# A change to a kernel

A Trainium2 kernel in raw Bass. Each change is traced through the code before it is run; then its result is given, and at the end why.

## The inputs

From the reference program:

~~~python
kernel_name = 'mk_adj_preln_d2_adj_r2_d7995d'
_drawn_inputs = setup_inputs
def setup_inputs(seed: int=0):
    np.random.seed(seed)
    _w = jnp.asarray
    def _rec_inputs():
        import jax
        import jax.numpy as jnp
        _gk = jax.random.key(seed)
        x = -0.0005207 + 1.001 * jax.random.normal(jax.random.fold_in(_gk, 1), (4096, 256), jnp.float32)
        _w = (1.0 + jnp.arange(4096, dtype=jnp.float32)) ** (-0.5)
        _w = _w / _w.mean()
        _pij = jnp.clip(0.00195312 * _w[:, None] * _w[None, :], 0.0, 1.0)
        _a = jax.random.uniform(jax.random.fold_in(_gk, 2), (4096, 4096)) < _pij
        _af = _a.astype(jnp.float32)
        adj = _af
        return (x, adj)
    x, adj = _rec_inputs()
    def _L0_gnn_setup():
        import jax, jax.numpy as jnp
        import numpy as np
        ALPHA = 0.2
        NEG_INF = -1000000000000.0
        key = jax.random.key(seed)
        k1, k2, k3, k4, k5 = jax.random.split(key, 5)
        N, F = (2048, 256)
        inp = jax.random.normal(k1, (N, F), dtype=jnp.float32)
        adj = jax.random.randint(k2, (N, N), 0, 2).astype(jnp.float32)
        W = jax.random.normal(k3, (F, F), dtype=jnp.float32) * (1.414 / np.sqrt(F))
        a = jax.random.normal(k4, (2 * F, 1), dtype=jnp.float32) * 0.05
        wtrans = jax.random.normal(k5, (2 * F, F), dtype=jnp.float32) * (1.414 / np.sqrt(1.5 * F))
        return {'inp': inp, 'adj': adj, 'W': W, 'a': a, 'wtrans': wtrans}
    _L0_gnn_all = _L0_gnn_setup()
    _L0_gnn_in = {k: v for k, v in _L0_gnn_all.items() if k in ('W', 'a', 'wtrans')}
    del _L0_gnn_all
    def _L1_gnn_setup():
        import jax, jax.numpy as jnp
        import numpy as np
        N = 4096
        D = 256
        L = 2
        NEG_SLOPE = 0.01
        def _gat_layer(x, W, adj):
            proj = x @ W
            Wh, Ws = jnp.split(proj, 2, axis=-1)
            scores = Wh @ Ws.T
            a = jax.nn.softmax(scores, axis=-1) * adj
            out = a @ Wh
            out = out + x
            return jax.nn.leaky_relu(out, NEG_SLOPE)
        key = jax.random.key(seed)
        k1, k2, k3 = jax.random.split(key, 3)
        inputs = jax.random.normal(k1, (N, D), dtype=jnp.float32)
        adj = jax.random.randint(k2, (N, N), 0, 2).astype(jnp.float32)
        W_stack = jax.random.normal(k3, (L, D, 2 * D), dtype=jnp.float32) * (1.0 / np.sqrt(D))
        return {'inputs': inputs, 'adj': adj, 'W_stack': W_stack}
    _L1_gnn_all = _L1_gnn_setup()
    _L1_gnn_in = {k: v for k, v in _L1_gnn_all.items() if k in ('W_stack',)}
    del _L1_gnn_all
    return {'x': x, 'adj': adj, 'L0_gnn_W': _L0_gnn_in['W'], 'L0_gnn_a': _L0_gnn_in['a'], 'L0_gnn_wtrans': _L0_gnn_in['wtrans'], 'L1_gnn_W_stack': _L1_gnn_in['W_stack']}
def setup_inputs(seed=0):
    import zlib
    import numpy as np
    out = dict(_drawn_inputs(seed))
    spreads = {}
    factors = {'L1_gnn_W_stack': 4.747}
    for name, (base, spread) in spreads.items():
        noise = np.random.default_rng([zlib.crc32(name.encode()), seed]).standard_normal(out[name].shape)
        drawn = base * np.exp(spread * noise) if base else spread * noise
        out[name] = jnp.asarray(drawn.astype(out[name].dtype))
    for name, factor in factors.items():
        out[name] = (out[name] * factor).astype(out[name].dtype)
    return out
~~~

## The kernel

This version passes the check below. Parts that the changes do not touch are left out, as marked.

~~~python
from contextlib import ExitStack
import concourse.bass as bass
from concourse import mybir
F32 = mybir.dt.float32
F32R = mybir.dt.float32r
ALU = mybir.AluOpType
ACT = mybir.ActivationFunctionType
AX = mybir.AxisListType.X
P = 128
BANK = 512
EPS = 1e-5
SLOPE_0 = 0.2
SLOPE_1 = 0.01
PENALTY = -1e30
LOWEST = -3e38
class Memory:
    def __init__(self, nc, ctx, phase):
        self.nc, self.ctx, self.phase = nc, ctx, phase
    def sbuf(self, name, shape, dtype=F32):
        return self.ctx.enter_context(self.nc.sbuf_tensor(f"{self.phase}_{name}", shape, dtype))
    def psum(self, name, shape):
        return self.ctx.enter_context(self.nc.psum_tensor(f"{self.phase}_{name}", shape, F32))
    def sem(self, name):
        return self.ctx.enter_context(self.nc.semaphore(f"{self.phase}_{name}"))
def wait(eng, sem, count):
    if not isinstance(count, int) or count > 0:
        eng.wait_ge(sem, count)
def in_register(eng, count):
    return count if isinstance(count, int) else eng.to_reg(count)
def pairs_of_tiles(eng, tiles, peel_last, step):
# ... lines 31 to 35 left out
    for t in range(tiles - peel_last, tiles):
        step(t, t % 2, t)
def identity_matrix(pool, ident, zeroed, made):
    pool.memset(ident[:], 0.0).then_inc(zeroed, 1)
    pool.wait_ge(zeroed, 1)
    pool.affine_select(out=ident[:], in_=ident[:], compare_op=ALU.not_equal, fill=1.0, base=0,
                       pattern=[[-1, P]], channel_multiplier=1).then_inc(made, 1)
def three_products(pe, out, lhs, rhs, first, last):
    (lhs_hi, lhs_lo), (rhs_hi, rhs_lo) = lhs, rhs
    pe.matmul(out, lhs_hi, rhs_hi, start=first, stop=False)
    pe.matmul(out, lhs_hi, rhs_lo, start=False, stop=False)
    return pe.matmul(out, lhs_lo, rhs_hi, start=False, stop=last)
class LayerNorm:
    def __init__(self, mem, tiles, width):
# ... lines 50 to 61 left out
        self.normed = mem.sem("normed")
    def statistics(self, dve, row, t):
        dve.bn_stats(self.stats[:, bass.ds(t, 1), :].rearrange("p a s -> p (a s)"), row).then_inc(self.stats_ready, 1)
    def join(self, dve, part, k):
        s, mean, var, diff = self.stats, self.mean[:, part], self.var[:, part], self.diff[:, part]
        dve.wait_ge(self.stats_ready, part.stop)
        dve.tensor_tensor(mean, s[:, part, 1], s[:, part, 4], ALU.add).then_inc(self.join_step, 1)
        dve.tensor_tensor(diff, s[:, part, 1], s[:, part, 4], ALU.subtract).then_inc(self.join_step, 1)
        dve.tensor_tensor(var, s[:, part, 2], s[:, part, 5], ALU.add).then_inc(self.join_step, 1)
        dve.wait_ge(self.join_step, 6 * k + 3)
        dve.tensor_scalar(mean, mean, 0.5, None, ALU.mult).then_inc(self.join_step, 1)
        dve.tensor_tensor(diff, diff, diff, ALU.mult).then_inc(self.join_step, 1)
        dve.tensor_scalar(var, var, 1.0 / self.width, EPS, ALU.mult, ALU.add).then_inc(self.join_step, 1)
        dve.wait_ge(self.join_step, 6 * k + 6)
        dve.scalar_tensor_tensor(out=var, in0=diff, scalar=0.25, in1=var, op0=ALU.mult,
                                 op1=ALU.add).then_inc(self.variance_ready, 1)
    def deviation(self, act, part, k):
        act.wait_ge(self.variance_ready, k + 1)
        act.activation(self.var[:, part], self.var[:, part], ACT.Sqrt).then_inc(self.deviation_ready, 1)
    def affine(self, dve, part, k):
        dve.wait_ge(self.deviation_ready, k + 1)
        dve.reciprocal(self.scale[:, part], self.var[:, part]).then_inc(self.affine_step, 1)
        dve.wait_ge(self.affine_step, 2 * k + 1)
        dve.scalar_tensor_tensor(out=self.shift[:, part], in0=self.mean[:, part], scalar=-1.0,
                                 in1=self.scale[:, part], op0=ALU.mult, op1=ALU.mult).then_inc(self.affine_step, 1)
    def apply(self, act, row, t):
        act.activation(row, row, ACT.Relu, bias=self.shift[:, bass.ds(t, 1)],
                       scale=self.scale[:, bass.ds(t, 1)]).then_inc(self.normed, 1)
def first_block(nc, x, adj, W, a, wtrans, x1_dram, x1_norm):
    N, D = x.shape
    T = N // P
    KT = D // P
    PIECE = 1024
    PIECES = N // PIECE
    GROUPS = N // BANK
    TURNS = BANK // P
    RING = 4
    with ExitStack() as ctx:
        keep = Memory(nc, ctx, "l0")
        h_hi = keep.sbuf("h_hi", [P, T, D], F32R)
        h_lo = keep.sbuf("h_lo", [P, T, D], F32R)
        r_row = keep.sbuf("r_row", [P, N])
        r_row_low = keep.sbuf("r_row_low", [P, N])
        s_high = keep.sbuf("s_high", [P, T])
        ident = keep.sbuf("ident", [P, P])
        wt_hi = keep.sbuf("wt_hi", [P, 2 * KT, D], F32R)
        wt_lo = keep.sbuf("wt_lo", [P, 2 * KT, D], F32R)
        with ExitStack() as inner:
            mem = Memory(nc, inner, "l0a")
            norm = LayerNorm(mem, T, D)
            rows = mem.sbuf("rows", [P, T, D])
            w_in = mem.sbuf("w_in", [P, KT, D])
            w_turned = mem.sbuf("w_turned", [P, KT, D])
            a_in = mem.sbuf("a_in", [P, 2 * KT])
            a_wide = mem.sbuf("a_wide", [P, 2 * KT, P])
            u_row = mem.sbuf("u_row", [P, 2, D])
            ones = mem.sbuf("ones", [P, P])
            wt_in = mem.sbuf("wt_in", [P, 2 * KT, D])
            junk = mem.sbuf("junk", [P, 2, D])
            r_col = mem.sbuf("r_col", [P, T])
            diag = mem.sbuf("diag", [P, 2, TURNS, P])
            turned = mem.psum("turned", [P, KT, D])
            u_psum = mem.psum("u_psum", [P, 2, D])
            r_psum = mem.psum("r_psum", [P, 2, BANK])
            PARTS = 4
            parts = [slice(k * T // PARTS, (k + 1) * T // PARTS) for k in range(PARTS)]
            rows_in = [mem.sem(f"rows_in{k}") for k in range(PARTS)]
            weights_in = mem.sem("weights_in")
            zeroed = mem.sem("zeroed")
            ident_made = mem.sem("ident_made")
            ones_made = mem.sem("ones_made")
            w_turns = mem.sem("w_turns")
            w_copied = mem.sem("w_copied")
            a_spread = mem.sem("a_spread")
            u_ready = mem.sem("u_ready")
            u_copied = mem.sem("u_copied")
            dots_done = mem.sem("dots_done")
            h_hi_made = mem.sem("h_hi_made")
            diag_made = mem.sem("diag_made")
            r_ready = mem.sem("r_ready")
            r_copied = mem.sem("r_copied")
            r_low_copied = mem.sem("r_low_copied")
            wt_hi_made = mem.sem("wt_hi_made")
            with nc.Block() as block:
                @block.sync
                def _(sp):
                    tiled = x.rearrange("(t p) d -> p t d", p=P)
                    for k, part in enumerate(parts):
                        sp.dma_start(rows[:, part, :], tiled[:, part, :]).then_inc(rows_in[k], 16)
                @block.gpsimd
                def _(pool):
                    pool.memset(ones[:], 1.0).then_inc(ones_made, 1)
                    identity_matrix(pool, ident, zeroed, ident_made)
                    pool.wait_ge(weights_in, 48)
                    pool.tensor_copy(wt_hi[:], wt_in[:]).then_inc(wt_hi_made, 1)
                    pool.wait_ge(wt_hi_made, 1)
                    pool.tensor_tensor(wt_lo[:], wt_in[:], wt_hi[:].bitcast(F32), ALU.subtract)
                    for k, part in enumerate(parts):
                        pool.wait_ge(h_hi_made, k + 1)
                        pool.tensor_tensor(h_lo[:, part, :], rows[:, part, :], h_hi[:, part, :].bitcast(F32),
                                           ALU.subtract)
                @block.scalar
                def _(act):
                    act.dma_start(w_in[:], W.rearrange("(k p) n -> p k n", p=P)).then_inc(weights_in, 16)
                    act.dma_start(a_in[:], a.rearrange("(k p) o -> p (k o)", p=P),
                                  allow_slow_non_contiguous=True).then_inc(weights_in, 16)
                    act.dma_start(wt_in[:], wtrans.rearrange("(k p) n -> p k n", p=P)).then_inc(weights_in, 16)
                    def norm_part(k):
                        norm.deviation(act, parts[k], k)
                        act.wait_ge(norm.affine_step, 2 * k + 2)
                        with act.Fori(parts[k].start, parts[k].stop) as t:
                            norm.apply(act, rows[:, bass.ds(t, 1), :].rearrange("p a d -> p (a d)"), t)
                        act.wait_ge(norm.normed, parts[k].stop)
                        act.copy(h_hi[:, parts[k], :], rows[:, parts[k], :]).then_inc(h_hi_made, 1)
                    def diagonals(g):
                        act.wait_ge(dots_done, 2 * TURNS * (g + 1))
                        wait(act, r_ready, g - 1)
                        for k in range(TURNS):
                            act.mul(diag[:, g % 2, k, :], ident[:], r_col[:, g * TURNS + k:g * TURNS + k + 1]
                                    ).then_inc(diag_made, 1)
                    def spread(g):
                        act.wait_ge(r_ready, g + 1)
                        act.copy(r_row[:, g * BANK:(g + 1) * BANK], r_psum[:, g % 2, :]).then_inc(r_copied, 1)
                    act.wait_ge(ident_made, 1)
                    per_part = GROUPS // PARTS
                    for k in range(PARTS + 2):
                        if k < PARTS:
                            norm_part(k)
                        if k >= 2:
                            for g in range((k - 2) * per_part, (k - 1) * per_part):
                                diagonals(g)
                                if g >= 1:
                                    spread(g - 1)
                    spread(GROUPS - 1)
                @block.vector
                def _(dve):
                    dve.wait_ge(weights_in, 48)
                    dve.wait_ge(ones_made, 1)
                    for k in range(2 * KT):
                        dve.tensor_scalar(a_wide[:, k, :], ones[:], a_in[:, k:k + 1],
                                          1.0 - SLOPE_0 if k < KT else 1.0, ALU.mult, ALU.mult
                                          ).then_inc(a_spread, 1)
                    dve.wait_ge(w_turns, 1)
                    dve.tensor_copy(w_turned[:], turned[:]).then_inc(w_copied, 1)
                    def dots(t):
                        row = rows[:, bass.ds(t, 1), :].rearrange("p a d -> p (a d)")
                        dve.wait_ge(norm.normed, t + 1)
                        wait(dve, dots_done, 2 * t)
                        for k, col in ((0, s_high), (1, r_col)):
                            dve.scalar_tensor_tensor(
                                out=junk[:, k, :], in0=row, scalar=1.0, in1=u_row[:, k, :], op0=ALU.mult,
                                op1=ALU.mult, accum_out=col[:, bass.ds(t, 1)]).then_inc(dots_done, 1)
                    def low_row(g):
                        cols = slice(g * BANK, (g + 1) * BANK)
                        dve.wait_ge(r_copied, g + 1)
                        dve.tensor_scalar(r_row_low[:, cols], r_row[:, cols], SLOPE_0, None, ALU.mult)
                    per_part = GROUPS // PARTS
                    for k in range(PARTS + 2):
                        if k < PARTS:
                            dve.wait_ge(rows_in[k], 16)
                            with dve.Fori(parts[k].start, parts[k].stop) as t:
                                norm.statistics(dve, rows[:, bass.ds(t, 1), :].rearrange("p a d -> p (a d)"), t)
                            norm.join(dve, parts[k], k)
                        if 1 <= k <= PARTS:
                            norm.affine(dve, parts[k - 1], k - 1)
                        if k == 1:
                            dve.wait_ge(u_ready, 1)
                            dve.tensor_copy(u_row[:], u_psum[:]).then_inc(u_copied, 1)
                            dve.wait_ge(u_copied, 1)
                        if k >= 2:
                            first = parts[k - 2].start
                            if first == 0:
                                dots(0)
                            with dve.Fori(max(first, 1), parts[k - 2].stop) as t:
                                dots(t)
                    for g in range(GROUPS):
                        low_row(g)
                @block.tensor
                def _(pe):
                    pe.wait_ge(ident_made, 1)
                    pe.wait_ge(weights_in, 48)
                    for k in range(KT):
                        for m in range(KT):
                            last = pe.transpose(turned[:, m, k * P:(k + 1) * P], w_in[:, k, m * P:(m + 1) * P],
                                                ident[:])
                    last.then_inc(w_turns, 1)
                    pe.wait_ge(w_copied, 1)
                    pe.wait_ge(a_spread, 2 * KT)
                    for half in range(2):
                        for k in range(KT):
                            last = pe.matmul(u_psum[:, half, :], a_wide[:, half * KT + k, :], w_turned[:, k, :],
                                             start=(k == 0), stop=(k == KT - 1))
                    last.then_inc(u_ready, 1)
                    for g in range(GROUPS):
                        pe.wait_ge(diag_made, TURNS * (g + 1))
                        wait(pe, r_copied, g - 1)
                        pe.matmul(r_psum[:, g % 2, :], ones[:], diag[:, g % 2, :, :].rearrange("p k n -> p (k n)"),
                                  start=True, stop=True).then_inc(r_ready, 1)
        with ExitStack() as inner:
            mem = Memory(nc, inner, "l0b")
            adj_pieces = mem.sbuf("adj_pieces", [P, PIECES, PIECE])
            score = mem.sbuf("score", [P, PIECE])
            pos = mem.sbuf("pos", [P, N])
            neg = mem.sbuf("neg", [P, 2, N])
# ... lines 266 to 279 left out
            acc = mem.psum("acc", [P, 2, BANK])
            means_psum = mem.psum("means_psum", [P, BANK])
            new_psum = mem.psum("new_psum", [P, BANK])
            adj_in = [mem.sem(f"adj_in{q}") for q in range(PIECES)]
            penalty_ready = mem.sem("penalty_ready")
            score_ready = mem.sem("score_ready")
            pos_masked = mem.sem("pos_masked")
            neg_masked = mem.sem("neg_masked")
# ... lines 288 to 307 left out
            LAG = 3
            G2 = 2 * GROUPS
            with nc.Block() as block:
                @block.sync
                def _(sp):
                    def load(t, q, free):
                        if free is not None:
                            wait(sp, neg_masked, free)
                        sp.dma_start(adj_pieces[:, q, :], adj[bass.ds(t * P, P), q * PIECE:(q + 1) * PIECE]
                                     ).then_inc(adj_in[q], 16)
                    for q in range(PIECES):
                        load(0, q, None)
                    for q in range(PIECES):
                        load(1, q, q + 1)
                    def step(t, u, known):
                        if known is None or known < T - 2:
                            for q in range(PIECES):
                                load(t + 2, q, PIECES * (t + 1) + q + 1)
                        wait(sp, x1_ready, t)
                        sp.dma_start(x_in[:], x[bass.ds(t * P, P), :]).then_inc(x_in_sem, 16)
                        if known != 0:
                            store(t - 1, 1 - u)
                    def store(t, u):
                        sp.dma_start(x1_dram[bass.ds(t * P, P), :], x1[:, u, :]).then_inc(x1_out[u], 16)
                    pairs_of_tiles(sp, T, 2, step)
                    sp.wait_ge(x1_ready, T)
                    store(T - 1, (T - 1) % 2)
                    for u in range(2):
                        sp.wait_ge(x1_out[u], 16 * (T // 2))
                @block.gpsimd
                def _(pool):
                    with pool.Fori(16, 16 * T + 16, 16) as arrived:
                        for q in range(PIECES):
                            pool.wait_ge(adj_in[q], 16)
                            pool.wait_ge(adj_in[q], arrived)
                            pool.tensor_scalar(adj_pieces[:, q, :], adj_pieces[:, q, :], 0.0, PENALTY,
                                               ALU.is_le, ALU.mult).then_inc(penalty_ready, 1)
                @block.scalar
                def _(act):
                    def exponential(t, q, sign, u):
# ... lines 348 to 351 left out
                        act.activation(piece, piece, ACT.Exp, bias=neg_max[:, u, sign:sign + 1],
                                       accum_out=sum_parts[:, u, sign, q:q + 1]).then_inc(done, 1)
                    def split(t, s):
                        n = G2 * t + s
                        act.wait_ge(turns, n + 1)
                        wait(act, products, n - RING + 1)
                        act.copy(turned_hi[:, s % RING, :], turn_psum[:, s % RING, :]).then_inc(hi_ready, 1)
                    def mean_rows(t, sign):
                        act.wait_ge(inverse_ready, t + 1)
                        wait(act, means_turned, t)
                        act.wait_ge(products, G2 * t + GROUPS * (sign + 1))
                        act.mul(means[:, sign, :], acc[:, sign, 0:D], inverse[:, sign:sign + 1]
                                ).then_inc(means_ready, 1)
                    def means_high(t):
                        act.wait_ge(means_turned, t + 1)
                        act.copy(means_hi[:], means_psum[:]).then_inc(means_hi_ready, 1)
                    def exp_low(t):
                        act.wait_ge(new_ready, t + 1)
                        wait(act, elu_ready, t)
                        act.activation(low[:], new_psum[:, 0:D], ACT.Relu, scale=-1.0).then_inc(low_ready, 1)
                        act.wait_ge(low_ready, t + 1)
# ... lines 373 to 398 left out
                def _(dve):
                    def masked(t, k, u, known_prep=None):
                        q, kind = divmod(k, 3)
                        cols = slice(q * PIECE, (q + 1) * PIECE)
                        if kind == 0:
                            if q == 0:
                                wait(dve, neg_max_ready, t)
                            wait(dve, turns, G2 * (t - 1) + 2 * q + 2)
                            dve.wait_ge(penalty_ready, PIECES * t + q + 1)
                            wait(dve, neg_masked, PIECES * t + q)
                            dve.scalar_tensor_tensor(
                                out=score[:], in0=r_row[:, cols], scalar=s_high[:, bass.ds(t, 1)],
                                in1=r_row_low[:, cols], op0=ALU.add, op1=ALU.max).then_inc(score_ready, 1)
                        elif kind == 1:
                            dve.wait_ge(score_ready, 1)
# ... lines 414 to 417 left out
                        else:
                            dve.tensor_tensor_reduce(neg[:, u, cols], adj_pieces[:, q, :], score[:], 1.0, LOWEST,
                                                     ALU.subtract, ALU.max, max_parts[:, 1, q:q + 1]
                                                     ).then_inc(neg_masked, 1)
                    def maxima(t, u):
                        dve.wait_ge(neg_masked, PIECES * (t + 1))
                        dve.tensor_reduce(neg_max[:, u, :], max_parts[:], AX, ALU.max, negate=True
                                          ).then_inc(neg_max_ready, 1)
# ... lines 426 to 431 left out
                    def totals(t, u):
                        dve.wait_ge(pos_exp, PIECES * (t + 1))
                        dve.wait_ge(neg_exp, PIECES * (t + 1))
                        wait(dve, means_ready, 2 * t)
                        for sign in range(2):
                            dve.tensor_reduce(total[:, sign:sign + 1], sum_parts[:, u, sign, :], AX, ALU.add,
# ... lines 438 to 444 left out
                    def finish_elu(t, u):
# ... lines 446 to 448 left out
                        dve.scalar_tensor_tensor(out=x1[:, u, :], in0=new_psum[:, 0:D], scalar=0.0, in1=low[:],
                                                 op0=ALU.max, op1=ALU.add).then_inc(elu_ready, 1)
                        dve.wait_ge(elu_ready, t + 1)
                        dve.wait_ge(x_in_sem, 16 * t + 16)
# ... lines 453 to 477 left out
                def _(pe):
                    def turn(t, s, u):
                        n = G2 * t + s
                        sign, g = divmod(s, GROUPS)
                        rows, done = ((pos, pos_exp), (neg[:, u, :], neg_exp))[sign]
                        pe.wait_ge(done, PIECES * t + g * BANK // PIECE + 1)
                        wait(pe, lo_ready, n - RING + 1)
                        for k in range(TURNS):
                            col = g * BANK + k * P
                            last = pe.transpose(turn_psum[:, s % RING, k * P:(k + 1) * P], rows[:, col:col + P],
                                                ident[:])
                        last.then_inc(turns, 1)
                    def weigh(t, s):
                        n = G2 * t + s
                        sign, g = divmod(s, GROUPS)
                        pe.wait_ge(hi_ready, n + 1)
                        pe.wait_ge(lo_ready, n + 1)
                        if g == 0:
                            wait(pe, means_ready, 2 * (t - 1) + sign + 1)
                        for k in range(TURNS):
                            j = g * TURNS + k
                            cols = slice(k * P, (k + 1) * P)
                            last = three_products(
                                pe, acc[:, sign, 0:D],
                                (turned_hi[:, s % RING, cols], turned_lo[:, s % RING, cols]),
                                (h_hi[:, j, :], h_lo[:, j, :]), j == 0, j == T - 1)
                        last.then_inc(products, 1)
                    def turn_means(t):
                        pe.wait_ge(means_ready, 2 * t + 2)
                        wait(pe, means_lo_ready, t)
                        for k in range(2 * KT):
                            last = pe.transpose(means_psum[:, k * P:(k + 1) * P],
                                                means[:, k // KT, (k % KT) * P:(k % KT + 1) * P], ident[:])
                        last.then_inc(means_turned, 1)
                    def project_means(t):
                        pe.wait_ge(means_lo_ready, t + 1)
                        wait(pe, elu_ready, t)
                        for k in range(2 * KT):
                            cols = slice(k * P, (k + 1) * P)
                            last = three_products(pe, new_psum[:, 0:D], (means_hi[:, cols], means_lo[:, cols]),
                                                  (wt_hi[:, k, :], wt_lo[:, k, :]), k == 0, k == 2 * KT - 1)
                        last.then_inc(new_ready, 1)
                    def step(t, u, known):
                        for s in range(G2):
                            turn(t, s, u)
                            if s >= LAG:
                                weigh(t, s - LAG)
                            elif known != 0:
                                weigh(t - 1, G2 - LAG + s)
                            if known != 0:
                                if s == 5:
                                    turn_means(t - 1)
                                if s == 7:
                                    project_means(t - 1)
                    pairs_of_tiles(pe, T, 2, step)
                    for s in range(G2 - LAG, G2):
                        weigh(T - 1, s)
                    turn_means(T - 1)
                    project_means(T - 1)
def attention_layer(nc, name, v, norm, W, adj, wh_dram, residual, result):
    N, D = v.shape
    T = N // P
    KT = D // P
    PIECE = 1024
    PIECES = N // PIECE
    GROUPS = N // BANK
    TURNS = BANK // P
    RING = 4
    SCORE_BANKS = 4
    TURN_BANKS = 2
    QUADS = T // TURNS
    with ExitStack() as ctx:
        keep = Memory(nc, ctx, name)
        ident = keep.sbuf("ident", [P, P])
# ... lines 552 to 555 left out
        with ExitStack() as inner:
# ... lines 557 to 564 left out
            OUTS = 2 * KT + TURNS * D // BANK
# ... lines 566 to 568 left out
            ident_made = mem.sem("ident_made")
            w_in_sem = mem.sem("w_in_sem")
# ... lines 571 to 606 left out
            def ring(o, u):
                return (OUTS * u + o) % RING
            with nc.Block() as block:
                @block.sync
                def _(sp):
                    sp.dma_start(w_in[:], W.rearrange("(k p) n -> p k n", p=P)).then_inc(w_in_sem, 16)
                    def load(c, u):
                        turned, stored = in_register(sp, c - 1), in_register(sp, 8 * (c - u))
                        wait(sp, v_turned, turned)
                        if norm is not None:
                            wait(sp, v_out[u], stored)
                        sp.dma_start(rows[:, u, :, :], by_tile[:, bass.ds(c * TURNS, TURNS), :]
                                     ).then_inc(rows_in[u], 16)
                        if norm is not None and not (isinstance(c, int) and c == 0):
                            store_rows(c - 1, 1 - u)
                    def store_rows(c, u):
                        sp.wait_ge(norm[1].normed, TURNS * (c + 1))
                        sp.dma_start(v_by_tile[:, bass.ds(c * TURNS, TURNS), :], rows[:, u, :, :]
                                     ).then_inc(v_out[u], 16)
                    def nothing(c, u):
                        pass
                    slots(sp, load, nothing)
                    if norm is not None:
                        store_rows(QUADS - 1, 1)
                        for u in range(2):
                            sp.wait_ge(v_out[u], 8 * QUADS)
                @block.gpsimd
                def _(pool):
                    identity_matrix(pool, ident, zeroed, ident_made)
                    def store_wh(c, u):
                        pool.wait_ge(out_lo_made, OUTS * c + KT)
                        for k in range(TURNS):
                            pool.dma_start(
                                wh_dram[bass.ds((c * TURNS + k) * P, P), :].rearrange("p (h n) -> p h n", n=P),
                                stage[:, u, :, :, k * P:(k + 1) * P].rearrange("p h k n -> p (h k) n")
                            ).then_inc(stage_out[u], 16)
                    def nothing(c, u):
                        pass
                    slots(pool, nothing, store_wh)
                    for u in range(2):
                        pool.wait_ge(stage_out[u], 16 * TURNS * QUADS // 2)
                @block.scalar
                def _(act):
                    if norm is not None:
                        norm[1].deviation(act, slice(0, T), 0)
                        act.wait_ge(norm[1].affine_step, 2)
                    def normalise(c, u):
                        if norm is not None:
                            act.wait_ge(rows_in[u], 8 * (c - u) + 16)
                            for k in range(TURNS):
                                norm[1].apply(act, rows[:, u, k, :], c * TURNS + k)
                    def turned_parts(c, u):
                        if isinstance(c, int) and c == 0:
                            normalise(0, 0)
                        act.wait_ge(v_turned, c + 1)
                        wait(act, out_ready, OUTS * (c - 1))
                        act.copy(vt_hi[:, u, :, :], vt_psum[:, u, :, :]).then_inc(vt_hi_made, 1)
                        if not (isinstance(c, int) and c == QUADS - 1):
                            normalise(c + 1, 1 - u)
                    def high_parts(c, u):
                        for o in range(OUTS):
                            act.wait_ge(out_ready, OUTS * c + o + 1)
                            if o == 0 and (not isinstance(c, int) or c > 1):
                                act.wait_ge(stage_out[u], 8 * TURNS * (c - u))
                            act.copy(split_to(o, c, u, True), out_psum[:, ring(o, u), :]).then_inc(out_hi_made, 1)
                    slots(act, turned_parts, high_parts)
                @block.vector
                def _(dve):
                    if norm is not None:
                        norm[1].join(dve, slice(0, T), 0)
                    dve.wait_ge(w_in_sem, 16)
                    dve.tensor_copy(w_hi[:], w_in[:]).then_inc(w_hi_made, 1)
                    dve.wait_ge(w_hi_made, 1)
                    if norm is not None:
                        norm[1].affine(dve, slice(0, T), 0)
                    dve.tensor_tensor(w_lo[:], w_in[:], w_hi[:].bitcast(F32), ALU.subtract).then_inc(w_lo_made, 1)
                    def turned_parts(c, u):
                        dve.wait_ge(vt_hi_made, c + 1)
                        dve.tensor_tensor(vt_lo[:, u, :, :], vt_psum[:, u, :, :], vt_hi[:, u, :, :].bitcast(F32),
                                          ALU.subtract).then_inc(vt_lo_made, 1)
                    def low_parts(c, u):
                        for o in range(OUTS):
                            dve.wait_ge(out_hi_made, OUTS * c + o + 1)
                            dve.tensor_tensor(split_to(o, c, u, False), out_psum[:, ring(o, u), :],
                                              split_to(o, c, u, True).bitcast(F32), ALU.subtract
                                              ).then_inc(out_lo_made, 1)
                    slots(dve, turned_parts, low_parts)
# ... lines 694 to 731 left out
        with ExitStack() as inner:
# ... lines 733 to 767 left out
            LOADS = 32 if residual is not None else 16
# ... lines 769 to 808 left out
                def _(act):
                    def exponential(t, q, u):
                        if q == 0:
                            act.wait_ge(neg_max_ready, t + 1)
                        piece = rows[:, u, q * PIECE:(q + 1) * PIECE]
                        act.activation(piece, piece, ACT.Exp, bias=neg_max[:, u:u + 1],
                                       accum_out=sum_parts[:, u, q:q + 1]).then_inc(exp_ready, 1)
                    def split(t, g):
                        n = GROUPS * t + g
                        act.wait_ge(turns, n + 1)
                        wait(act, products, n - RING + 1)
                        act.copy(turned_hi[:, g % RING, :], turn_psum[:, g % TURN_BANKS, :]).then_inc(hi_ready, 1)
                    for q in range(PIECES):
                        exponential(0, q, 0)
                    def step(t, u, known):
                        for g in range(GROUPS):
                            split(t, g)
                            if g < PIECES and known != T - 1:
                                exponential(t + 1, g, 1 - u)
                    pairs_of_tiles(act, T, 2, step)
# ... lines 829 to 942 left out
def build(nc, x, adj, W, a, wtrans, w_stack, out):
    N, D = x.shape
    x1 = nc.dram_tensor("x1_rows", (N, D), F32, kind="Internal").ap()
    h2 = nc.dram_tensor("h2_rows", (N, D), F32, kind="Internal").ap()
    v1 = nc.dram_tensor("v1_rows", (N, D), F32, kind="Internal").ap()
    wh = nc.dram_tensor("wh_tiles", (N, 2 * D), F32, kind="Internal").ap()
# ... lines 949 to 953 left out
_INS = ["x", "adj", "L0_gnn_W", "L0_gnn_a", "L0_gnn_wtrans", "L1_gnn_W_stack"]
def kernel(**inputs):
# ... lines 956 to 961 left out
    for name in _INS:
        arr = _np.ascontiguousarray(inputs[name])
        arrays[f"in_{name}_dram"] = arr
        args.append(nc.dram_tensor(f"in_{name}_dram", arr.shape, _mybir.dt.from_np(arr.dtype),
                                   kind="ExternalInput").ap())
    shape = inputs["x"].shape
    args.append(nc.dram_tensor("out_0_dram", shape, _mybir.dt.float32, kind="ExternalOutput").ap())
# ... lines 969 to 972 left out
~~~

## The check

Each version is built for the chip and then run in the instruction-level simulator with its race detector on. The run must end, and the outputs must be finite and agree with the reference within bounds. A version can fail by a data race, a semaphore race, a deadlock, NaN or inf, wrong values, a read of memory that it has not written, or a refusal by the build. The simulator fills memory that was never written with NaN and refuses most reads of bytes that still belong to an earlier tile.

## Change 1, to the kernel above

~~~diff
--- before.py
+++ after.py
@@ -106,27 +106,32 @@
         ident = keep.sbuf("ident", [P, P])
         wt_hi = keep.sbuf("wt_hi", [P, 2 * KT, D], F32R)
         wt_lo = keep.sbuf("wt_lo", [P, 2 * KT, D], F32R)
+        adj_pieces = keep.sbuf("adj_pieces", [P, PIECES, PIECE])
+        adj_in = [keep.sem(f"adj_in{q}") for q in range(PIECES)]
+        penalty_ready = keep.sem("penalty_ready")
         with ExitStack() as inner:
             mem = Memory(nc, inner, "l0a")
             norm = LayerNorm(mem, T, D)
             rows = mem.sbuf("rows", [P, T, D])
             w_in = mem.sbuf("w_in", [P, KT, D])
-            w_turned = mem.sbuf("w_turned", [P, KT, D])
+            w_turned = mem.sbuf("w_turned", [P, KT * D])
             a_in = mem.sbuf("a_in", [P, 2 * KT])
             a_wide = mem.sbuf("a_wide", [P, 2 * KT, P])
-            u_row = mem.sbuf("u_row", [P, 2, D])
+            u_wide = mem.sbuf("u_wide", [P, 2, KT, P])
             ones = mem.sbuf("ones", [P, P])
             wt_in = mem.sbuf("wt_in", [P, 2 * KT, D])
-            junk = mem.sbuf("junk", [P, 2, D])
-            r_col = mem.sbuf("r_col", [P, T])
-            diag = mem.sbuf("diag", [P, 2, TURNS, P])
-            turned = mem.psum("turned", [P, KT, D])
-            u_psum = mem.psum("u_psum", [P, 2, D])
+            h_turned = mem.sbuf("h_turned", [P, 2, KT, BANK])
+            turn_psum = mem.psum("turn_psum", [P, 2, KT, BANK])
+            u_psum = mem.psum("u_psum", [P, 2, KT, P])
             r_psum = mem.psum("r_psum", [P, 2, BANK])
+            s_psum = mem.psum("s_psum", [P, BANK])
             PARTS = 4
             parts = [slice(k * T // PARTS, (k + 1) * T // PARTS) for k in range(PARTS)]
+            per_part = GROUPS // PARTS
             rows_in = [mem.sem(f"rows_in{k}") for k in range(PARTS)]
-            weights_in = mem.sem("weights_in")
+            w_in_sem = mem.sem("w_in_sem")
+            a_in_sem = mem.sem("a_in_sem")
+            wt_in_sem = mem.sem("wt_in_sem")
             zeroed = mem.sem("zeroed")
             ident_made = mem.sem("ident_made")
             ones_made = mem.sem("ones_made")
@@ -135,10 +140,11 @@
             a_spread = mem.sem("a_spread")
             u_ready = mem.sem("u_ready")
             u_copied = mem.sem("u_copied")
-            dots_done = mem.sem("dots_done")
             h_hi_made = mem.sem("h_hi_made")
-            diag_made = mem.sem("diag_made")
+            h_turns = mem.sem("h_turns")
+            h_copied = [mem.sem(f"h_copied{k}") for k in range(KT)]
             r_ready = mem.sem("r_ready")
+            s_ready = mem.sem("s_ready")
             r_copied = mem.sem("r_copied")
             r_low_copied = mem.sem("r_low_copied")
             wt_hi_made = mem.sem("wt_hi_made")
@@ -148,24 +154,30 @@
                     tiled = x.rearrange("(t p) d -> p t d", p=P)
                     for k, part in enumerate(parts):
                         sp.dma_start(rows[:, part, :], tiled[:, part, :]).then_inc(rows_in[k], 16)
+                    for q in range(PIECES):
+                        sp.dma_start(adj_pieces[:, q, :], adj[0:P, q * PIECE:(q + 1) * PIECE]).then_inc(adj_in[q], 16)
                 @block.gpsimd
                 def _(pool):
                     pool.memset(ones[:], 1.0).then_inc(ones_made, 1)
                     identity_matrix(pool, ident, zeroed, ident_made)
-                    pool.wait_ge(weights_in, 48)
+                    pool.wait_ge(wt_in_sem, 16)
                     pool.tensor_copy(wt_hi[:], wt_in[:]).then_inc(wt_hi_made, 1)
                     pool.wait_ge(wt_hi_made, 1)
                     pool.tensor_tensor(wt_lo[:], wt_in[:], wt_hi[:].bitcast(F32), ALU.subtract)
+                    for q in range(PIECES):
+                        pool.wait_ge(adj_in[q], 16)
+                        pool.tensor_scalar(adj_pieces[:, q, :], adj_pieces[:, q, :], 0.0, PENALTY,
+                                           ALU.is_le, ALU.mult).then_inc(penalty_ready, 1)
                     for k, part in enumerate(parts):
                         pool.wait_ge(h_hi_made, k + 1)
                         pool.tensor_tensor(h_lo[:, part, :], rows[:, part, :], h_hi[:, part, :].bitcast(F32),
                                            ALU.subtract)
                 @block.scalar
                 def _(act):
-                    act.dma_start(w_in[:], W.rearrange("(k p) n -> p k n", p=P)).then_inc(weights_in, 16)
+                    act.dma_start(w_in[:], W.rearrange("(k p) n -> p k n", p=P)).then_inc(w_in_sem, 16)
                     act.dma_start(a_in[:], a.rearrange("(k p) o -> p (k o)", p=P),
-                                  allow_slow_non_contiguous=True).then_inc(weights_in, 16)
-                    act.dma_start(wt_in[:], wtrans.rearrange("(k p) n -> p k n", p=P)).then_inc(weights_in, 16)
+                                  allow_slow_non_contiguous=True).then_inc(a_in_sem, 16)
+                    act.dma_start(wt_in[:], wtrans.rearrange("(k p) n -> p k n", p=P)).then_inc(wt_in_sem, 16)
                     def norm_part(k):
                         norm.deviation(act, parts[k], k)
                         act.wait_ge(norm.affine_step, 2 * k + 2)
@@ -173,93 +185,111 @@
                             norm.apply(act, rows[:, bass.ds(t, 1), :].rearrange("p a d -> p (a d)"), t)
                         act.wait_ge(norm.normed, parts[k].stop)
                         act.copy(h_hi[:, parts[k], :], rows[:, parts[k], :]).then_inc(h_hi_made, 1)
-                    def diagonals(g):
-                        act.wait_ge(dots_done, 2 * TURNS * (g + 1))
-                        wait(act, r_ready, g - 1)
-                        for k in range(TURNS):
-                            act.mul(diag[:, g % 2, k, :], ident[:], r_col[:, g * TURNS + k:g * TURNS + k + 1]
-                                    ).then_inc(diag_made, 1)
-                    def spread(g):
+                    def copy_turned(g):
+                        act.wait_ge(h_turns, g + 1)
+                        wait(act, s_ready, g - 1)
+                        act.copy(h_turned[:, g % 2, 0, :], turn_psum[:, g % 2, 0, :]).then_inc(h_copied[0], 1)
+                    def take_r(g):
                         act.wait_ge(r_ready, g + 1)
                         act.copy(r_row[:, g * BANK:(g + 1) * BANK], r_psum[:, g % 2, :]).then_inc(r_copied, 1)
-                    act.wait_ge(ident_made, 1)
-                    per_part = GROUPS // PARTS
-                    for k in range(PARTS + 2):
+                    norm_part(0)
+                    for k in range(1, PARTS + 1):
                         if k < PARTS:
                             norm_part(k)
-                        if k >= 2:
-                            for g in range((k - 2) * per_part, (k - 1) * per_part):
-                                diagonals(g)
-                                if g >= 1:
-                                    spread(g - 1)
-                    spread(GROUPS - 1)
+                        for g in range((k - 1) * per_part, k * per_part):
+                            copy_turned(g)
+                            if g >= 1:
+                                take_r(g - 1)
+                    take_r(GROUPS - 1)
                 @block.vector
                 def _(dve):
-                    dve.wait_ge(weights_in, 48)
+                    def take_statistics(k):
+                        dve.wait_ge(rows_in[k], 16)
+                        with dve.Fori(parts[k].start, parts[k].stop) as t:
+                            norm.statistics(dve, rows[:, bass.ds(t, 1), :].rearrange("p a d -> p (a d)"), t)
+                        norm.join(dve, parts[k], k)
+                    def copy_turned(g):
+                        dve.wait_ge(h_turns, g + 1)
+                        wait(dve, s_ready, g - 1)
+                        dve.tensor_copy(h_turned[:, g % 2, 1, :], turn_psum[:, g % 2, 1, :]
+                                        ).then_inc(h_copied[1], 1)
+                    def take_low_r(g):
+                        dve.wait_ge(r_ready, g + 1)
+                        dve.tensor_scalar(r_row_low[:, g * BANK:(g + 1) * BANK], r_psum[:, g % 2, :], SLOPE_0, None,
+                                          ALU.mult).then_inc(r_low_copied, 1)
+                    take_statistics(0)
+                    dve.wait_ge(a_in_sem, 16)
                     dve.wait_ge(ones_made, 1)
                     for k in range(2 * KT):
                         dve.tensor_scalar(a_wide[:, k, :], ones[:], a_in[:, k:k + 1],
                                           1.0 - SLOPE_0 if k < KT else 1.0, ALU.mult, ALU.mult
                                           ).then_inc(a_spread, 1)
+                    norm.affine(dve, parts[0], 0)
                     dve.wait_ge(w_turns, 1)
-                    dve.tensor_copy(w_turned[:], turned[:]).then_inc(w_copied, 1)
-                    def dots(t):
-                        row = rows[:, bass.ds(t, 1), :].rearrange("p a d -> p (a d)")
-                        dve.wait_ge(norm.normed, t + 1)
-                        wait(dve, dots_done, 2 * t)
-                        for k, col in ((0, s_high), (1, r_col)):
-                            dve.scalar_tensor_tensor(
-                                out=junk[:, k, :], in0=row, scalar=1.0, in1=u_row[:, k, :], op0=ALU.mult,
-                                op1=ALU.mult, accum_out=col[:, bass.ds(t, 1)]).then_inc(dots_done, 1)
-                    def low_row(g):
-                        cols = slice(g * BANK, (g + 1) * BANK)
-                        dve.wait_ge(r_copied, g + 1)
-                        dve.tensor_scalar(r_row_low[:, cols], r_row[:, cols], SLOPE_0, None, ALU.mult)
-                    per_part = GROUPS // PARTS
-                    for k in range(PARTS + 2):
+                    dve.tensor_copy(w_turned[:], turn_psum[:, 0, 0, :]).then_inc(w_copied, 1)
+                    for k in range(1, PARTS + 1):
                         if k < PARTS:
-                            dve.wait_ge(rows_in[k], 16)
-                            with dve.Fori(parts[k].start, parts[k].stop) as t:
-                                norm.statistics(dve, rows[:, bass.ds(t, 1), :].rearrange("p a d -> p (a d)"), t)
-                            norm.join(dve, parts[k], k)
-                        if 1 <= k <= PARTS:
-                            norm.affine(dve, parts[k - 1], k - 1)
+                            take_statistics(k)
+                            norm.affine(dve, parts[k], k)
                         if k == 1:
                             dve.wait_ge(u_ready, 1)
-                            dve.tensor_copy(u_row[:], u_psum[:]).then_inc(u_copied, 1)
-                            dve.wait_ge(u_copied, 1)
-                        if k >= 2:
-                            first = parts[k - 2].start
-                            if first == 0:
-                                dots(0)
-                            with dve.Fori(max(first, 1), parts[k - 2].stop) as t:
-                                dots(t)
-                    for g in range(GROUPS):
-                        low_row(g)
+                            dve.tensor_copy(u_wide[:], u_psum[:]).then_inc(u_copied, 1)
+                        for g in range((k - 1) * per_part, k * per_part):
+                            copy_turned(g)
+                            if g >= 1:
+                                take_low_r(g - 1)
+                    take_low_r(GROUPS - 1)
+                    dve.wait_ge(s_ready, GROUPS)
+                    dve.tensor_copy(s_high[:], s_psum[:, 0:T])
                 @block.tensor
                 def _(pe):
                     pe.wait_ge(ident_made, 1)
-                    pe.wait_ge(weights_in, 48)
+                    pe.wait_ge(w_in_sem, 16)
                     for k in range(KT):
                         for m in range(KT):
-                            last = pe.transpose(turned[:, m, k * P:(k + 1) * P], w_in[:, k, m * P:(m + 1) * P],
-                                                ident[:])
+                            last = pe.transpose(turn_psum[:, 0, 0, m * D + k * P:m * D + (k + 1) * P],
+                                                w_in[:, k, m * P:(m + 1) * P], ident[:])
                     last.then_inc(w_turns, 1)
                     pe.wait_ge(w_copied, 1)
                     pe.wait_ge(a_spread, 2 * KT)
                     for half in range(2):
+                        for m in range(KT):
+                            for k in range(KT):
+                                last = pe.matmul(u_psum[:, half, m, :], w_turned[:, k * D + m * P:k * D + (m + 1) * P],
+                                                 a_wide[:, half * KT + k, :], start=(k == 0), stop=(k == KT - 1))
+                    last.then_inc(u_ready, 1)
+                    def turn_group(g):
+                        pe.wait_ge(norm.normed, TURNS * (g + 1))
                         for k in range(KT):
-                            last = pe.matmul(u_psum[:, half, :], a_wide[:, half * KT + k, :], w_turned[:, k, :],
+                            wait(pe, h_copied[k], g - 1)
+                        for i in range(TURNS):
+                            for k in range(KT):
+                                last = pe.transpose(turn_psum[:, g % 2, k, i * P:(i + 1) * P],
+                                                    rows[:, g * TURNS + i, k * P:(k + 1) * P], ident[:])
+                        last.then_inc(h_turns, 1)
+                    def scores_of_group(g):
+                        for k in range(KT):
+                            pe.wait_ge(h_copied[k], g + 1)
+                        wait(pe, r_copied, g - 1)
+                        wait(pe, r_low_copied, g - 1)
+                        for k in range(KT):
+                            last = pe.matmul(r_psum[:, g % 2, :], u_wide[:, 1, k, :], h_turned[:, g % 2, k, :],
                                              start=(k == 0), stop=(k == KT - 1))
-                    last.then_inc(u_ready, 1)
-                    for g in range(GROUPS):
-                        pe.wait_ge(diag_made, TURNS * (g + 1))
-                        wait(pe, r_copied, g - 1)
-                        pe.matmul(r_psum[:, g % 2, :], ones[:], diag[:, g % 2, :, :].rearrange("p k n -> p (k n)"),
-                                  start=True, stop=True).then_inc(r_ready, 1)
+                        last.then_inc(r_ready, 1)
+                        for i in range(TURNS):
+                            t = g * TURNS + i
+                            for k in range(KT):
+                                last = pe.matmul(s_psum[:, t:t + 1], h_turned[:, g % 2, k, i * P:(i + 1) * P],
+                                                 u_wide[:, 0, k, 0:1], start=(k == 0), stop=(k == KT - 1))
+                        last.then_inc(s_ready, 1)
+                    turn_group(0)
+                    pe.wait_ge(u_copied, 1)
+                    for g in range(1, GROUPS):
+                        turn_group(g)
+                        scores_of_group(g - 1)
+                    scores_of_group(GROUPS - 1)
         with ExitStack() as inner:
             mem = Memory(nc, inner, "l0b")
-            adj_pieces = mem.sbuf("adj_pieces", [P, PIECES, PIECE])
             score = mem.sbuf("score", [P, PIECE])
             pos = mem.sbuf("pos", [P, N])
             neg = mem.sbuf("neg", [P, 2, N])
@@ -280,8 +310,6 @@
             acc = mem.psum("acc", [P, 2, BANK])
             means_psum = mem.psum("means_psum", [P, BANK])
             new_psum = mem.psum("new_psum", [P, BANK])
-            adj_in = [mem.sem(f"adj_in{q}") for q in range(PIECES)]
-            penalty_ready = mem.sem("penalty_ready")
             score_ready = mem.sem("score_ready")
             pos_masked = mem.sem("pos_masked")
             neg_masked = mem.sem("neg_masked")
@@ -311,12 +339,9 @@
                 @block.sync
                 def _(sp):
                     def load(t, q, free):
-                        if free is not None:
-                            wait(sp, neg_masked, free)
+                        wait(sp, neg_masked, free)
                         sp.dma_start(adj_pieces[:, q, :], adj[bass.ds(t * P, P), q * PIECE:(q + 1) * PIECE]
                                      ).then_inc(adj_in[q], 16)
-                    for q in range(PIECES):
-                        load(0, q, None)
                     for q in range(PIECES):
                         load(1, q, q + 1)
                     def step(t, u, known):
@@ -336,7 +361,7 @@
                         sp.wait_ge(x1_out[u], 16 * (T // 2))
                 @block.gpsimd
                 def _(pool):
-                    with pool.Fori(16, 16 * T + 16, 16) as arrived:
+                    with pool.Fori(32, 16 * T + 16, 16) as arrived:
                         for q in range(PIECES):
                             pool.wait_ge(adj_in[q], 16)
                             pool.wait_ge(adj_in[q], arrived)
~~~

### Trace

1. The diff, hunk by hunk.
 - Setup: `adj_pieces`, `adj_in` and `penalty_ready` move to `keep`. `w_turned` is flattened. `u_wide`, `h_turned`, `turn_psum` and `s_psum` arrive; `u_row`, `junk`, `r_col`, `diag` and `turned` go. `weights_in` becomes three semaphores; `h_turns`, `h_copied[k]` and `s_ready` are added.
 - Sync, first block: loads adjacency tile 0.
 - Pool: waits `wt_in_sem`, makes four penalties.
 - Scalar: `copy_turned` and `take_r` replace `diagonals` and `spread`.
 - Vector: `copy_turned`, `take_low_r` and the final `s_high` copy replace `dots` and `low_row`.
 - Tensor: transposes h and forms r and s by matmul.
 - Second block: load 0 is removed, and the pool loop starts at 32.

2. Space. PSUM: `turn_psum` is 2·2·512·4 = 8 KiB, four banks. `u_psum` is 2·2·128·4 = 2 KiB, one bank. `r_psum` takes two and `s_psum` one, giving exactly eight. SBUF for `keep` is 32+32+16+16+4+4+16 KiB plus small rows, about 121 KiB. The visible first-phase buffers add about 53 KiB, plus small norm columns, below the limit. In the second block `adj_pieces` only changes owner.

3. Adjacency handover. Tile 0 raises each `adj_in[q]` to 16 and the pool waits 16 before its in-place write. `penalty_ready` reaches 4. The second block's loop runs `arrived` = 32, 48, ..., 512, which is 31 trips, ending at 4+124 = 128. Vector's `PIECES * t + q + 1` is 1 at the first piece and 128 at the last. Load 1 waits `neg_masked` q+1, after tile 0's last read of that piece. The counts agree.

4. Weights. The DMAs now have separate semaphores. PE waits `w_in_sem`, Vector `a_in_sem`, and pool `wt_in_sem`, each at 16 and before its own read. Scalar drops `ident_made`, and its remaining work reads no `ident`. This closes.

5. W algebra. The transpose goes to column `m * D + k * P`, at most 256+128+128 = 512, inside bank (0,0). Thus `w_turned[n, m*D+row]` = W[row, mP+n]. The new matmul takes `w_turned[:, k*D + m*P : ...]` as stationary and `a_wide` as moving. Partition p then receives the sum over n of W[mP+p, n]·a[n], repeated along 128 columns. That is u for feature block m, as required. Four sequential accumulation groups share `u_psum`; each finishes before the next clears the bits, so finished data remain.

6. r and s. `h_turned[:, g%2, k, i*P:...]` holds features on partitions and nodes on columns. With `u_wide[:, 1, k, :]` stationary, each output partition gets r for 512 nodes. With h stationary and `u_wide[:, 0, k, 0:1]` moving, `s_psum[:, t]` gets one s per node. Factors 0.8 and 1.0 remain in `a_wide`. Each of 32 columns starts and stops before the next, and `tensor_copy(s_high[:], s_psum[:, 0:T])` waits `s_ready` 8. Values agree.

7. Could the new waits form a cycle? First trip: Vector makes statistics 0, spread and affine 0; Scalar norms tiles 0–7. PE forms u, turns group 0 at `normed` 4, then waits `u_copied`. Vector reaches it after affine 1, which needs only Scalar's deviation 1, issued directly after norm part 0. PE turns group 1 at 8 and scores group 0 after both `h_copied` reach 1. Middle, k=2: groups 2 and 3 need `normed` 12 and 16, present after part 1. `take_r(2)` needs scores 2, which follow turn 3. Last: turn 7 needs 32, then scores 6 and 7 feed `take_r(7)` and `take_low_r(7)`. No cycle.

8. Ring reuse. Turning group 2 writes half 0 after both `h_copied` are at least 1. Filling `h_turned` half 0 for group 2 waits `s_ready` 1; that increment follows all of group 0's matmuls, and the Trainium skill's TensorE page says matmuls complete in program order. Scores 2 overwrite `r_psum` half 0 after `r_copied` 1 and `r_low_copied` 1. The last group likewise waits 6. PE writes and their readers are ordered.

9. Are two readers ever on one bank? For `turn_psum`, Scalar reads `[:, g % 2, 0, :]` and Vector `[:, g % 2, 1, :]`, different 2 KiB banks. For r, Scalar has `act.wait_ge(r_ready, g + 1)` then reads `r_psum[:, g % 2, :]`. Vector has `dve.wait_ge(r_ready, g + 1)` then reads the same `r_psum[:, g % 2, :]`. At g=0 both wait for 1; at g=3 both wait for 4; at g=7 both wait for 8. Same bank, all four quadrants, 512 columns.

10. Does a line order those two reads? `r_copied` and `r_low_copied` are each waited on only by PE, before group g+2. Vector's former `dve.wait_ge(r_copied, g + 1)` went with `low_row`, which read SBUF `r_row`. For g=0 both engines finish `copy_turned(1)` and sit at the same `r_ready` threshold, so one matmul increment releases both. The Trainium skill's PSUM page warns that a ScalarE read and a VectorE read in one bank and quadrant collide, reads against reads included, and that the hardware does not arbitrate. No line separates them.

11. Neighbours. Norm's in-place write still follows `affine_step`, after Vector's statistics of that part. Pool's h_lo read of `rows` coexists with PE's read, and nothing writes `rows` after `normed`. `s_high` is written by the final Vector instruction and read in the next block.

12. Weighing. Algebra, counts, space and ring reuse close. What stays open is the unordered Scalar and Vector read of one `r_psum` bank, first met at group 0 and repeated through group 7. Both are reads, so the bytes themselves do not conflict; the fault rests on the bank rule. Whether the check reports read against read is the remaining uncertainty. The forecast is a PSUM bank conflict.

Verdict before the run: it fails with a data race (chance of passing: 45 in 100).

### Result

The version failed with a data race.

~~~text
PsumBankConflict: PSUM bank conflict (core 0): Activation READ(l0a_r_psum) and the earlier DVE READ(l0a_r_psum) both use PSUM bank 5, partitions 0-31, and nothing orders them: the earlier instruction is DVE instruction #43 and engine Activation is only synchronized with DVE instructions through #41.
Prior Instruction I-318 : DVE TensorScalarPtr wait:S[l0a_r_ready]>=1 out=[dt.float32@l0_r_row_low_set:[[4096, 128], [1, 512]]] in=[dt.float32@l0a_r_psum_set:[[1024, 128], [1, 512]], 0.2] op0=AluOpType.mult reverse0=False op1=AluOpType.bypass reverse1=False apply_transpose=False is_tensor_scalar_addr=False is_scalar_tensor_tensor=False is_tensor_tensor_scan=False negate_second_output=False  update:S[l0a_r_low_copied]++1
Current Instruction I-148 : ACT TensorCopy wait:S[l0a_r_ready]>=1 out=[dt.float32@l0_r_row_set:[[4096, 128], [1, 512]]] in=[dt.float32@l0a_r_psum_set:[[1024, 128], [1, 512]]]  update:S[l0a_r_copied]++1
~~~

## Trying a fix

Steps 9 and 10 already found this: at group 0 `take_low_r` is DVE #43 and `take_r` the Activation read, both released by `l0a_r_ready` >= 1, on bank 5. Activation knows DVE only through #41. Making Vector wait on `r_copied` supplies the missing order for every group.

~~~diff
--- before.py
+++ after.py
@@ -215,5 +215,5 @@
                                         ).then_inc(h_copied[1], 1)
                     def take_low_r(g):
-                        dve.wait_ge(r_ready, g + 1)
+                        dve.wait_ge(r_copied, g + 1)
                         dve.tensor_scalar(r_row_low[:, g * BANK:(g + 1) * BANK], r_psum[:, g % 2, :], SLOPE_0, None,
                                           ALU.mult).then_inc(r_low_copied, 1)
~~~

`r_copied` at g + 1 means that Scalar's read of group g has finished, and PE still waits for both counts before rewriting the half. The new risk is a cycle: `take_r(g)` needs scores g, which need only `copy_turned` results that Vector produced earlier, so none appears. Later `r_copied` increments come from the same Scalar queue, in order. Space is unchanged. A second fault hidden behind the first stop remains the main doubt, a modest one. Chance of passing: 88 in 100.

The patched version passed the check.

The run bears out the cause and the patch cures the fault: Vector's read of each group in `r_psum` now comes after Scalar's read of the same group. No other place in the changed first block needs such a wait. The forecast's "need only `copy_turned` results that Vector produced earlier" is too narrow: PE also waits for `u_copied` before its first scores, and `scores_of_group(g)` waits for `r_copied` and `r_low_copied` at g - 1. Before scores g, for g below 7, PE also turns group g + 1, which waits for `normed`. None of these closes a cycle. The patched version was not run on a chip.

## Why change 1 failed

The deciding rule is in the Trainium skill's PSUM page and in the message: two engines must not access one bank and quadrant with nothing ordering them, two reads included. Before the change, `low_row` waited for `r_copied` and read `r_row` in SBUF, so Scalar was the one reader of `r_psum`.

A run on a chip would be harmed if the reads overlapped: that page measured error status 1004 and mostly wrong data for colliding reads. This kernel on a chip: not run.

The trace in hindsight. Steps 9 and 10 decided it, and both hold. The counts recompute: eight PSUM banks, 31 pool trips ending at `penalty_ready` 128, and a last PE wait on `r_copied` of 6. Vector's last wait on it in the patched version is 8. Step 12's open doubt, "Whether the check reports read against read", is settled: it does, at group 0 as forecast. The run of the patched version showed no second fault. Step 3 leans on partly unprinted code for the second block, where `masked` has omitted lines; the failing run does not test that part, but the patched version keeps it and passed.

To carry over. When a change makes a second engine read a PSUM bank and quadrant that another engine also reads, as here where an SBUF copy was the source before, look for a wait that orders the two reads; a shared producer semaphore orders both readers after the matmul but not against each other.
